# A change to a kernel

A Trainium2 kernel in Tile for eight cores. Each change is traced through the code before it is run; then its result is given, and at the end why.

## The inputs

From the reference program:

~~~python
kernel_name = 'mk_macaron_d1_jaxref_r8_653b6c'
~~~

The reference program's inputs, by name, type and shape, before any split over the cores:

~~~text
L0_attn_x: bfloat16 [16, 256, 256]
L0_attn_weight: bfloat16 [2, 256]
L0_attn_bias: bfloat16 [256]
L0_attn_decay_value: bfloat16 [2, 1]
L0_ffn_SU_ug: bfloat16 [256]
L0_ffn_SU_dp: bfloat16 [1024]
L0_ffn_Wscale_ug: bfloat16 [2048]
L0_ffn_Wscale_dp: bfloat16 [256]
L0_ffn_W_up: bfloat16 [1024, 256]
L0_ffn_W_gate: bfloat16 [1024, 256]
L0_ffn_W_down: bfloat16 [256, 1024]
~~~

## The kernel

This version passes the check below.

~~~python
import numpy as np
from concourse import mybir
F32 = mybir.dt.float32
BF16 = mybir.dt.bfloat16
I32 = mybir.dt.int32
ALU = mybir.AluOpType
ACT = mybir.ActivationFunctionType
AXES = ("core_a", "core_b", "hbm")
GROUP = [list(range(8))]
EPS = 1e-5
def input_shard_spec():
    return {
        "L0_attn_x": (AXES, None, None),
        "L0_ffn_W_up": (AXES, None),
        "L0_ffn_W_gate": (AXES, None),
        "L0_ffn_W_down": (AXES, None),
        "L0_ffn_Wscale_dp": (AXES,),
    }
def _sylvester(n):
    i = np.arange(n)
    bits = np.array([[bin(a & b).count("1") & 1 for b in i] for a in i])
    return (1 - 2 * bits).astype(np.float32)
def _constants():
    import ml_dtypes
    h = _sylvester(128)
    eye = np.eye(128, dtype=np.float32)
    c1 = np.concatenate([eye, eye, -eye, h], axis=1)
    s8 = _sylvester(8)
    c2 = np.zeros((32, 4, 2, 8, 32), dtype=np.float32)
    for d in range(32):
        for jh in range(4):
            for c in range(2):
                c2[d, jh, c, :, d] = s8[:, jh * 2 + c]
    return c1.astype(ml_dtypes.bfloat16), c2.reshape(128, 512).astype(ml_dtypes.bfloat16)
def kernel(tc, ins, outs):
    nc = tc.nc
    out = outs[0]
    x = ins["L0_attn_x"]
    c1_np, c2_np = _constants()
    c1_d = nc.inline_tensor(c1_np, name="c1")
    c2_d = nc.inline_tensor(c2_np, name="c2")
    with (
        tc.sbuf_pool(name="const", bufs=1) as cp,
        tc.sbuf_pool(name="act", bufs=1) as ap,
        tc.sbuf_pool(name="work", bufs=3) as wp,
        tc.psum_pool(name="ps", bufs=1) as pp,
    ):
        c1 = cp.tile([128, 512], BF16, name="c1t")
        wug = cp.tile([128, 2, 256], BF16, name="wug")
        xin = cp.tile([128, 4, 256], BF16, name="xin")
        wdn = cp.tile([128, 2, 128], BF16, name="wdn")
        c2 = cp.tile([128, 2, 256], BF16, name="c2t")
        vec = cp.tile([32, 128], BF16, name="vec")
        ws4 = cp.tile([128, 1], BF16, name="ws4")
        w1b = cp.tile([128, 256], BF16, name="w1b")
        bias = cp.tile([128, 256], BF16, name="biasb")
        dcy = cp.tile([128, 2], BF16, name="dcy")
        nc.sync.dma_start(out=wug[:, 0, :], in_=ins["L0_ffn_W_up"][:, :])
        nc.scalar.dma_start(out=c1[:], in_=c1_d[:, :])
        nc.sync.dma_start(out=wug[:, 1, :], in_=ins["L0_ffn_W_gate"][:, :])
        nc.scalar.dma_start(out=vec[0:2, :], in_=ins["L0_ffn_SU_ug"].rearrange("(r p) -> r p", p=128))
        nc.sync.dma_start(out=xin[:], in_=x.rearrange("b e s -> (b e) s").rearrange("(p t) s -> p t s", p=128))
        nc.gpsimd.dma_start(out=vec[2:18, :], in_=ins["L0_ffn_Wscale_ug"].rearrange("(r p) -> r p", p=128))
        nc.gpsimd.dma_start(out=vec[18:26, :], in_=ins["L0_ffn_SU_dp"].rearrange("(r p) -> r p", p=128))
        nc.gpsimd.dma_start(out=vec[26:28, :], in_=ins["L0_attn_weight"][0, :].rearrange("(r p) -> r p", p=128))
        nc.sync.dma_start(
            out=wdn[:].rearrange("p c l -> p (c l)"),
            in_=ins["L0_ffn_W_down"].rearrange("d (jh jl) -> (d jh) jl", jh=4),
        )
        nc.scalar.dma_start(out=c2[:].rearrange("p c f -> p (c f)"), in_=c2_d[:, :])
        wsd = ins["L0_ffn_Wscale_dp"]
        for d4 in range(1):
            nc.gpsimd.dma_start(out=ws4[:], in_=wsd[:].unsqueeze(1).unsqueeze(2).to_broadcast([32, 4, 1]))
        nc.gpsimd.dma_start(out=dcy[:], in_=ins["L0_attn_decay_value"][:, :].rearrange("a b -> b a").to_broadcast([128, 2]))
        nc.gpsimd.dma_start(out=w1b[:], in_=ins["L0_attn_weight"][1:2, :].to_broadcast([128, 256]))
        nc.gpsimd.dma_start(out=bias[:], in_=ins["L0_attn_bias"][:].unsqueeze(0).to_broadcast([128, 256]))
        eye = c1[:, 0:128]
        had = c1[:, 384:512]
        negh = cp.tile([128, 2], F32, name="negh")
        nc.gpsimd.memset(negh[:], -0.5)
        vps = pp.tile([128, 32], BF16, name="vps", tag="tr", bufs=2)
        nc.tensor.transpose(vps[:, 0:28], vec[0:28, :], c1[0:28, 0:28])
        vt = cp.tile([128, 28], F32, name="vt")
        nc.vector.tensor_copy(vt[:], vps[:, 0:28])
        suv = cp.tile([128, 2], F32, name="suv")
        nc.vector.tensor_scalar(suv[:], vt[:, 0:2], 1.0 / 16.0, None, ALU.mult)
        cvec = cp.tile([128, 8], F32, name="cvec")
        nc.vector.scalar_tensor_tensor(cvec[:], vt[:, 2:10], 0.5 / 32.0, vt[:, 18:26], ALU.mult, ALU.mult)
        t1 = pp.tile([128, 2, 256], F32, name="t1", tag="ug", bufs=3)
        for ug in range(2):
            for kb in range(2):
                nc.tensor.matmul(
                    t1[:, ug, :], lhsT=wug[:, ug, kb * 128 : kb * 128 + 128],
                    rhs=c1[:, kb * 128 : kb * 128 + 256], start=(kb == 0), stop=(kb == 1),
                )
        t1s = cp.tile([128, 2, 256], BF16, name="t1s")
        nc.scalar.copy(t1s[:, 0, :], t1[:, 0, :])
        nc.vector.tensor_copy(t1s[:, 1, :], t1[:, 1, :])
        t2 = pp.tile([128, 2, 2, 128], F32, name="t2", tag="ug", bufs=3)
        nc.tensor.matmul(
            t2[:].rearrange("p u h m -> p (u h m)"), lhsT=had, rhs=t1s[:].rearrange("p u f -> p (u f)"),
            start=True, stop=True,
        )
        mine = [cp.tile([128, 2, 128], BF16, name=f"mine{u}") for u in range(2)]
        for u in (1, 0):
            nc.scalar.activation(mine[u][:, 0, :], t2[:, u, 0, :], ACT.Copy, scale=suv[:, 0:1])
            nc.vector.tensor_scalar(mine[u][:, 1, :], t2[:, u, 1, :], suv[:, 1:2], None, ALU.mult)
        ws4f = cp.tile([128, 1], F32, name="ws4f")
        nc.vector.tensor_copy(ws4f[:], ws4[:])
        c2s = cp.tile([128, 2, 256], BF16, name="c2s")
        nc.vector.tensor_scalar(c2s[:], c2[:], ws4f[:, 0:1], None, ALU.mult)
        d1 = pp.tile([128, 256], F32, name="d1", tag="acc", bufs=2)
        for c in range(2):
            nc.tensor.matmul(d1[:], lhsT=wdn[:, c, :], rhs=c2s[:, c, :], start=(c == 0), stop=(c == 1))
        d1s = cp.tile([128, 256], BF16, name="d1s")
        nc.scalar.copy(d1s[:], d1[:])
        d2 = pp.tile([128, 8, 32], F32, name="d2", tag="acc", bufs=2)
        nc.tensor.matmul(d2[:].rearrange("p i d -> p (i d)"), lhsT=had, rhs=d1s[:], start=True, stop=True)
        mined = cp.tile([128, 8, 32], BF16, name="mined")
        nc.vector.tensor_tensor(mined[:], d2[:], cvec[:].unsqueeze(2).to_broadcast([128, 8, 32]), ALU.mult)
        wall = [cp.tile([128, 8, 2, 128], BF16, name=f"wall{u}") for u in range(2)]
        wdall = cp.tile([128, 8, 8, 32], BF16, name="wdall")
        with tc.collective(replica_groups=GROUP, shared_outs=[wall[0][:], wall[1][:], wdall[:]], sems=3) as cc:
            for u in (1, 0):
                inc = cc.remote_dma_broadcast_einops(
                    wall[u][:].rearrange("p r h l -> p r (h l)"), mine[u][:].rearrange("p h l -> p (h l)"),
                    remote_sem=cc.sems[u], repeat="R p f -> S p R f",
                )
                cc.wait_inc(cc.sems[u], inc, acquire=[wall[u][:]])
            inc = cc.remote_dma_broadcast_einops(
                wdall[:].rearrange("p r i d -> p r (i d)"), mined[:].rearrange("p i d -> p (i d)"),
                remote_sem=cc.sems[2], repeat="R p f -> S p R f",
            )
            cc.wait_inc(cc.sems[2], inc, acquire=[wdall[:]])
        dcl = cp.tile([128, 2], F32, name="dcl")
        nc.gpsimd.tensor_scalar(dcl[:], dcy[:], 0.9, 1.0, ALU.max, ALU.min)
        lnd = cp.tile([128, 2], F32, name="lnd")
        nc.scalar.activation(lnd[:], dcl[:], ACT.Ln)
        wat = cp.tile([128, 2, 256], BF16, name="wat")
        for sb in range(2):
            lo = sb * 128
            w = 256 - lo
            ei = wp.tile([128, 256], I32, name="ei", bufs=2)
            nc.gpsimd.iota(ei[:, 0:w], pattern=[[1, w]], base=0, channel_multiplier=-1)
            ef = wp.tile([128, 256], F32, name="ef", bufs=2)
            nc.gpsimd.tensor_scalar(ef[:, 0:w], ei[:, 0:w], 0.0, None, ALU.max)
            p0 = wp.tile([128, 256], F32, name="p0", bufs=2)
            p1 = wp.tile([128, 256], F32, name="p1", bufs=2)
            nc.scalar.activation(p0[:, 0:w], ef[:, 0:w], ACT.Exp, scale=lnd[:, 0:1])
            nc.scalar.activation(p1[:, 0:w], ef[:, 0:w], ACT.Exp, scale=lnd[:, 1:2])
            nc.gpsimd.tensor_tensor(p1[:, 0:w], p1[:, 0:w], w1b[:, lo:256], ALU.mult)
            nc.vector.scalar_tensor_tensor(
                p0[:, 0:w], p0[:, 0:w], vt[:, 26 + sb : 27 + sb], p1[:, 0:w], ALU.mult, ALU.add
            )
            nc.gpsimd.affine_select(
                wat[:, sb, lo:256], p0[:, 0:w], pattern=[[1, w]], compare_op=ALU.is_ge, fill=0.0,
                base=0, channel_multiplier=-1,
            )
        def layernorm_t(src, tag):
            st = wp.tile([128, 2, 6], F32, name="st")
            mv = wp.tile([128, 2, 2], F32, name="mv")
            ve = wp.tile([128, 2], F32, name="ve")
            rs = wp.tile([128, 2], F32, name="rs")
            xn = wp.tile([128, 2, 256], BF16, name="xn")
            for t in range(2):
                nc.vector.bn_stats(st[:, t, :], src[:, t, :])
                nc.vector.bn_aggr(mv[:, t, :], st[:, t, :])
            nc.vector.tensor_scalar(ve[:], mv[:, :, 1], EPS, None, ALU.add)
            nc.gpsimd.tensor_tensor(rs[:], ve[:], negh[:], ALU.pow)
            for t in range(2):
                nc.vector.tensor_scalar(
                    xn[:, t, :], src[:, t, :], mv[:, t, 0:1], rs[:, t : t + 1], ALU.subtract, ALU.mult
                )
            tp = pp.tile([128, 2, 256], BF16, name="tp", tag="tr", bufs=2)
            for hb in range(2):
                for t in range(2):
                    nc.tensor.transpose(tp[:, hb, t * 128 : t * 128 + 128], xn[:, t, hb * 128 : hb * 128 + 128], eye)
            xt = ap.tile([128, 2, 256], BF16, name="xt", tag="xt", bufs=3)
            nc.scalar.copy(xt[:], tp[:])
            return xt
        def up_gate(xt):
            zs = []
            for m in range(8):
                ps = pp.tile([128, 2, 256], F32, name="ps", tag="ug", bufs=3)
                for ug in (1, 0):
                    for hb in range(2):
                        nc.tensor.matmul(
                            ps[:, ug, :], lhsT=wall[ug][:, m, hb, :], rhs=xt[:, hb, :], start=(hb == 0), stop=(hb == 1)
                        )
                sg = wp.tile([128, 256], BF16, name="sg", bufs=4)
                nc.scalar.activation(sg[:], ps[:, 1, :], ACT.Silu, scale=vt[:, 10 + m : 11 + m])
                z = ap.tile([128, 256], BF16, name="z", tag=f"z{m}", bufs=2)
                nc.vector.tensor_tensor(z[:], ps[:, 0, :], sg[:], ALU.mult)
                zs.append((m, z))
            return zs
        def down(zs, res, dst):
            acc = pp.tile([128, 2, 256], F32, name="acc", tag="acc", bufs=2)
            for t in range(2):
                for n, (ib, z) in enumerate(zs):
                    nc.tensor.matmul(
                        acc[:, t, :], lhsT=z[:, t * 128 : t * 128 + 128], rhs=wdall[:, :, ib, :],
                        start=(n == 0), stop=(n == 7),
                    )
                nc.vector.tensor_tensor(dst[t], acc[:, t, :], res[:, t, :], ALU.add)
        def attention(xt, x1, x2):
            x1b = wp.tile([128, 2, 256], F32, name="x1b", bufs=2)
            for t in range(2):
                nc.gpsimd.tensor_tensor(x1b[:, t, :], x1[:, t, :], bias[:], ALU.add)
            acc = pp.tile([128, 2, 256], F32, name="at", tag="at", bufs=1)
            for t in range(2):
                nc.tensor.matmul(
                    acc[:, t, :], lhsT=xt[:, 0, t * 128 : t * 128 + 128], rhs=wat[:, 0, :], start=True, stop=False
                )
                nc.tensor.matmul(
                    acc[:, t, 128:256], lhsT=xt[:, 1, t * 128 : t * 128 + 128], rhs=wat[:, 1, 128:256],
                    start=False, stop=True,
                )
                nc.vector.tensor_tensor(x2[:, t, :], acc[:, t, :], x1b[:, t, :], ALU.add)
        x1 = [ap.tile([128, 2, 256], F32, name=f"x1{h}") for h in range(2)]
        x2 = [ap.tile([128, 2, 256], F32, name=f"x2{h}") for h in range(2)]
        outv = out.rearrange("b e s -> (b e) s").rearrange("(r p t) s -> p r t s", r=8, p=128, t=4)
        xts = [layernorm_t(xin[:, 2 * h : 2 * h + 2, :], "a") for h in range(2)]
        for h in range(2):
            zs = up_gate(xts[h])
            down(zs, xin[:, 2 * h : 2 * h + 2, :], [x1[h][:, t, :] for t in range(2)])
        for h in range(2):
            xt = layernorm_t(x1[h], "b")
            attention(xt, x1[h], x2[h])
        xts = [layernorm_t(x2[h], "c") for h in range(2)]
        ot = [ap.tile([128, 256], BF16, name=f"ot{t}") for t in range(4)]
        oall = [ap.tile([128, 8, 256], BF16, name=f"oall{t}") for t in range(4)]
        with tc.collective(replica_groups=GROUP, shared_outs=[o[:] for o in oall], sems=4) as cc:
            for h in range(2):
                zs = up_gate(xts[h])
                down(zs, x2[h], [ot[2 * h + t][:] for t in range(2)])
                for t in (2 * h, 2 * h + 1):
                    inc = cc.remote_dma_broadcast_einops(
                        oall[t][:], ot[t][:], remote_sem=cc.sems[t], repeat="R p f -> S p R f"
                    )
                    cc.wait_inc(cc.sems[t], inc, acquire=[oall[t][:]])
                    nc.sync.dma_start(out=outv[:, :, t, :], in_=oall[t][:])
~~~

## The check

Each version is built for the chip and then run in the instruction-level simulator with its race detector on. The run must end, and the outputs must be finite and agree with the reference within bounds. A version can fail by a data race, a semaphore race, a deadlock, NaN or inf, wrong values, a read of memory that it has not written, or a refusal by the build. The simulator fills memory that was never written with NaN and refuses most reads of bytes that still belong to an earlier tile. Tile gives a tile its slot at its first write; tiles of one tag take their slots in the order in which the code first writes them, while other ready work may be reordered; a deadlock over slots is found when the kernel is built. The race detector takes semaphore waits and drains, with what follows from them, as order. Queue order serves between TensorE's matmuls and transposes, except in the row-tile case below; on another engine it does not order a compute instruction's write after an earlier compute instruction's read, whatever the distance. It also counts as data races, when nothing orders them, two engines on one PSUM bank and 32-partition quadrant, reads included; two matmuls from different row tiles of one tiling mode into one bank and quadrant; and two Pool instructions in which different Q7 cores both read or both write the same 16 partitions, the cores being counted from each operand's start partition. A wait on an engine's compute instruction covers its earlier compute instructions. Most reads of SBUF or PSUM bytes last written under another tensor's name are refused, padding included.

## Change 1, to the kernel above

~~~diff
--- before.py
+++ after.py
@@ -2,9 +2,9 @@
 from concourse import mybir
 F32 = mybir.dt.float32
 BF16 = mybir.dt.bfloat16
-I32 = mybir.dt.int32
 ALU = mybir.AluOpType
 ACT = mybir.ActivationFunctionType
+ENG = mybir.EngineType
 AXES = ("core_a", "core_b", "hbm")
 GROUP = [list(range(8))]
 EPS = 1e-5
@@ -23,219 +23,392 @@
 def _constants():
     import ml_dtypes
     h = _sylvester(128)
-    eye = np.eye(128, dtype=np.float32)
-    c1 = np.concatenate([eye, eye, -eye, h], axis=1)
     s8 = _sylvester(8)
     c2 = np.zeros((32, 4, 2, 8, 32), dtype=np.float32)
     for d in range(32):
         for jh in range(4):
             for c in range(2):
                 c2[d, jh, c, :, d] = s8[:, jh * 2 + c]
-    return c1.astype(ml_dtypes.bfloat16), c2.reshape(128, 512).astype(ml_dtypes.bfloat16)
+    return h.astype(ml_dtypes.bfloat16), c2.reshape(128, 512).astype(ml_dtypes.bfloat16)
 def kernel(tc, ins, outs):
     nc = tc.nc
-    out = outs[0]
-    x = ins["L0_attn_x"]
-    c1_np, c2_np = _constants()
-    c1_d = nc.inline_tensor(c1_np, name="c1")
-    c2_d = nc.inline_tensor(c2_np, name="c2")
     with (
         tc.sbuf_pool(name="const", bufs=1) as cp,
         tc.sbuf_pool(name="act", bufs=1) as ap,
         tc.sbuf_pool(name="work", bufs=3) as wp,
         tc.psum_pool(name="ps", bufs=1) as pp,
+        tc.manual_schedule(engines={ENG.PE, ENG.Activation, ENG.DVE, ENG.Pool, ENG.SP}),
     ):
-        c1 = cp.tile([128, 512], BF16, name="c1t")
-        wug = cp.tile([128, 2, 256], BF16, name="wug")
-        xin = cp.tile([128, 4, 256], BF16, name="xin")
-        wdn = cp.tile([128, 2, 128], BF16, name="wdn")
-        c2 = cp.tile([128, 2, 256], BF16, name="c2t")
-        vec = cp.tile([32, 128], BF16, name="vec")
-        ws4 = cp.tile([128, 1], BF16, name="ws4")
-        w1b = cp.tile([128, 256], BF16, name="w1b")
-        bias = cp.tile([128, 256], BF16, name="biasb")
-        dcy = cp.tile([128, 2], BF16, name="dcy")
-        nc.sync.dma_start(out=wug[:, 0, :], in_=ins["L0_ffn_W_up"][:, :])
-        nc.scalar.dma_start(out=c1[:], in_=c1_d[:, :])
-        nc.sync.dma_start(out=wug[:, 1, :], in_=ins["L0_ffn_W_gate"][:, :])
-        nc.scalar.dma_start(out=vec[0:2, :], in_=ins["L0_ffn_SU_ug"].rearrange("(r p) -> r p", p=128))
-        nc.sync.dma_start(out=xin[:], in_=x.rearrange("b e s -> (b e) s").rearrange("(p t) s -> p t s", p=128))
-        nc.gpsimd.dma_start(out=vec[2:18, :], in_=ins["L0_ffn_Wscale_ug"].rearrange("(r p) -> r p", p=128))
-        nc.gpsimd.dma_start(out=vec[18:26, :], in_=ins["L0_ffn_SU_dp"].rearrange("(r p) -> r p", p=128))
-        nc.gpsimd.dma_start(out=vec[26:28, :], in_=ins["L0_attn_weight"][0, :].rearrange("(r p) -> r p", p=128))
-        nc.sync.dma_start(
-            out=wdn[:].rearrange("p c l -> p (c l)"),
-            in_=ins["L0_ffn_W_down"].rearrange("d (jh jl) -> (d jh) jl", jh=4),
+        _body(tc, nc, ins, outs[0], cp, ap, wp, pp)
+def _body(tc, nc, ins, out, cp, ap, wp, pp):
+    x = ins["L0_attn_x"]
+    had_np, c2_np = _constants()
+    had_d = nc.inline_tensor(had_np, name="had")
+    c2_d = nc.inline_tensor(c2_np, name="c2")
+    wg = cp.tile([128, 256], BF16, name="wg")
+    wu = cp.tile([128, 256], BF16, name="wu")
+    had = cp.tile([128, 128], BF16, name="hadt")
+    xin = [cp.tile([128, 2, 256], BF16, name=f"xin{h}") for h in range(2)]
+    su_raw = cp.tile([128, 2], BF16, name="su_raw")
+    wdn = cp.tile([128, 256], BF16, name="wdn")
+    c2 = cp.tile([128, 2, 256], BF16, name="c2t")
+    vec = cp.tile([14, 256], BF16, name="vec")
+    ws4 = cp.tile([128, 1], BF16, name="ws4")
+    w1b = cp.tile([128, 256], BF16, name="w1b")
+    bias = cp.tile([128, 256], BF16, name="biasb")
+    dcy = cp.tile([128, 2], BF16, name="dcy")
+    xv = x.rearrange("b e s -> (b e) s").rearrange("(p t) s -> p t s", p=128)
+    dma = nc.sync.dma_start
+    dma(out=xin[0][:], in_=xv[:, 0:2, :])
+    nc.scalar.dma_start(out=wg[:], in_=ins["L0_ffn_W_gate"][:, :])
+    dma(out=had[:], in_=had_d[:, :])
+    dma(out=su_raw[:], in_=ins["L0_ffn_SU_ug"].rearrange("(h p) -> p h", p=128))
+    dma(out=wu[:], in_=ins["L0_ffn_W_up"][:, :])
+    dma(out=xin[1][:], in_=xv[:, 2:4, :])
+    dma(out=vec[0:8, :], in_=ins["L0_ffn_Wscale_ug"].rearrange("(r p) -> r p", p=256))
+    dma(out=vec[8:12, :], in_=ins["L0_ffn_SU_dp"].rearrange("(r p) -> r p", p=256))
+    dma(out=vec[12:14, :], in_=ins["L0_attn_weight"][:, :])
+    dma(out=wdn[:], in_=ins["L0_ffn_W_down"].rearrange("d (jh jl) -> (d jh) jl", jh=4))
+    dma(out=ws4[:], in_=ins["L0_ffn_Wscale_dp"][:].unsqueeze(1).unsqueeze(2).to_broadcast([32, 4, 1]))
+    dma(out=c2[:].rearrange("p c f -> p (c f)"), in_=c2_d[:, :])
+    dma(out=dcy[:], in_=ins["L0_attn_decay_value"][:, :].rearrange("a b -> b a").to_broadcast([128, 2]))
+    dma(out=w1b[:], in_=ins["L0_attn_weight"][1:2, :].to_broadcast([128, 256]))
+    dma(out=bias[:], in_=ins["L0_attn_bias"][:].unsqueeze(0).to_broadcast([128, 256]))
+    wt = cp.tile([128, 256], BF16, name="wt")
+    nc.vector.memset(wt[:], 1.0)
+    eye = cp.tile([128, 2, 128], BF16, name="eye")
+    nc.gpsimd.affine_select(
+        eye[:, 0, :], wt[:, 0:128], pattern=[[-1, 128]], compare_op=ALU.is_equal, fill=0.0, base=0, channel_multiplier=1
+    )
+    nc.vector.tensor_scalar(eye[:, 1, :], eye[:, 0, :], -1.0, None, ALU.mult)
+    ident = eye[:, 0, :]
+    negh = cp.tile([128, 4], F32, name="negh")
+    nc.gpsimd.memset(negh[:], -0.5)
+    lnp = cp.tile([128, 2], F32, name="lnp")
+    nc.gpsimd.iota(lnp[:], pattern=[[0, 2]], base=0, channel_multiplier=-1, allow_small_or_imprecise_dtypes=True)
+    warm = pp.tile([128, 256], F32, name="warm", tag="acc", bufs=2)
+    for _ in range(14):
+        nc.tensor.matmul(warm[:], lhsT=wt[:, 0:128], rhs=wt[:], start=True, stop=True)
+    class Norm:
+        def __init__(self, src):
+            self.src = src
+            self.xt = ap.tile([128, 2, 256], BF16, name="xt", tag="xt", bufs=3)
+            self.mv, self.rs, self.nb, self.xn = [None] * 2, [None] * 2, [None] * 2, [None] * 2
+        def stats(self, t):
+            st = wp.tile([128, 6], F32, name="st", bufs=4)
+            mv = wp.tile([128, 2], F32, name="mv", bufs=4)
+            rs = wp.tile([128, 1], F32, name="rs", bufs=4)
+            nc.vector.bn_stats(st[:], self.src(t))
+            nc.vector.bn_aggr(mv[:], st[:])
+            ve = wp.tile([128, 1], F32, name="ve", bufs=4)
+            nc.gpsimd.tensor_scalar(ve[:], mv[:, 1:2], EPS, None, ALU.add)
+            nc.gpsimd.tensor_tensor(rs[:], ve[:], negh[:, 0:1], ALU.pow)
+            self.mv[t], self.rs[t] = mv, rs
+        def neg(self, t):
+            nb = wp.tile([128, 1], F32, name="nb", bufs=4)
+            nc.gpsimd.tensor_scalar(nb[:], self.mv[t][:, 0:1], self.rs[t][:, 0:1], -1.0, ALU.mult, ALU.mult)
+            self.nb[t] = nb
+        def apply(self, t, eng):
+            xn = wp.tile([128, 256], BF16, name="xn", bufs=4)
+            if eng == "dve":
+                nc.vector.tensor_scalar(
+                    xn[:], self.src(t), self.mv[t][:, 0:1], self.rs[t][:, 0:1], ALU.subtract, ALU.mult
+                )
+            else:
+                nc.scalar.activation(
+                    xn[:], self.src(t), ACT.Identity, scale=self.rs[t][:, 0:1], bias=self.nb[t][:, 0:1]
+                )
+            self.xn[t] = xn
+        def trans(self, t, eng):
+            tp = pp.tile([128, 2, 128], BF16, name="tp", tag="tr", bufs=2)
+            for hb in range(2):
+                nc.tensor.transpose(tp[:, hb, :], self.xn[t][:, hb * 128 : hb * 128 + 128], ident)
+            dst = self.xt[:, :, t * 128 : t * 128 + 128]
+            if eng == "dve":
+                nc.vector.tensor_copy(dst, tp[:])
+            else:
+                nc.scalar.copy(dst, tp[:])
+    n1a = Norm(lambda t: xin[0][:, t, :])
+    n1a.stats(0)
+    suf = cp.tile([128, 2], F32, name="suf")
+    def fold(w, name, tag):
+        t1 = pp.tile([128, 256], F32, name=f"t1{name}", tag=tag, bufs=2)
+        nc.tensor.matmul(
+            t1[:], lhsT=w[:, 0:128], rhs=ident.unsqueeze(1).to_broadcast([128, 2, 128]), start=True, stop=False
         )
-        nc.scalar.dma_start(out=c2[:].rearrange("p c f -> p (c f)"), in_=c2_d[:, :])
-        wsd = ins["L0_ffn_Wscale_dp"]
-        for d4 in range(1):
-            nc.gpsimd.dma_start(out=ws4[:], in_=wsd[:].unsqueeze(1).unsqueeze(2).to_broadcast([32, 4, 1]))
-        nc.gpsimd.dma_start(out=dcy[:], in_=ins["L0_attn_decay_value"][:, :].rearrange("a b -> b a").to_broadcast([128, 2]))
-        nc.gpsimd.dma_start(out=w1b[:], in_=ins["L0_attn_weight"][1:2, :].to_broadcast([128, 256]))
-        nc.gpsimd.dma_start(out=bias[:], in_=ins["L0_attn_bias"][:].unsqueeze(0).to_broadcast([128, 256]))
-        eye = c1[:, 0:128]
-        had = c1[:, 384:512]
-        negh = cp.tile([128, 2], F32, name="negh")
-        nc.gpsimd.memset(negh[:], -0.5)
-        vps = pp.tile([128, 32], BF16, name="vps", tag="tr", bufs=2)
-        nc.tensor.transpose(vps[:, 0:28], vec[0:28, :], c1[0:28, 0:28])
-        vt = cp.tile([128, 28], F32, name="vt")
-        nc.vector.tensor_copy(vt[:], vps[:, 0:28])
-        suv = cp.tile([128, 2], F32, name="suv")
-        nc.vector.tensor_scalar(suv[:], vt[:, 0:2], 1.0 / 16.0, None, ALU.mult)
-        cvec = cp.tile([128, 8], F32, name="cvec")
-        nc.vector.scalar_tensor_tensor(cvec[:], vt[:, 2:10], 0.5 / 32.0, vt[:, 18:26], ALU.mult, ALU.mult)
-        t1 = pp.tile([128, 2, 256], F32, name="t1", tag="ug", bufs=3)
-        for ug in range(2):
-            for kb in range(2):
-                nc.tensor.matmul(
-                    t1[:, ug, :], lhsT=wug[:, ug, kb * 128 : kb * 128 + 128],
-                    rhs=c1[:, kb * 128 : kb * 128 + 256], start=(kb == 0), stop=(kb == 1),
-                )
-        t1s = cp.tile([128, 2, 256], BF16, name="t1s")
-        nc.scalar.copy(t1s[:, 0, :], t1[:, 0, :])
-        nc.vector.tensor_copy(t1s[:, 1, :], t1[:, 1, :])
-        t2 = pp.tile([128, 2, 2, 128], F32, name="t2", tag="ug", bufs=3)
         nc.tensor.matmul(
-            t2[:].rearrange("p u h m -> p (u h m)"), lhsT=had, rhs=t1s[:].rearrange("p u f -> p (u f)"),
-            start=True, stop=True,
+            t1[:], lhsT=w[:, 128:256], rhs=eye[:].rearrange("p a b -> p (a b)"), start=False, stop=True
         )
-        mine = [cp.tile([128, 2, 128], BF16, name=f"mine{u}") for u in range(2)]
-        for u in (1, 0):
-            nc.scalar.activation(mine[u][:, 0, :], t2[:, u, 0, :], ACT.Copy, scale=suv[:, 0:1])
-            nc.vector.tensor_scalar(mine[u][:, 1, :], t2[:, u, 1, :], suv[:, 1:2], None, ALU.mult)
+        t1s = cp.tile([128, 256], BF16, name=f"t1s{name}")
+        nc.scalar.copy(t1s[:], t1[:])
+        t2 = pp.tile([128, 2, 64, 2], F32, name=f"t2{name}", tag=tag, bufs=2)
+        nc.tensor.matmul(t2[:].rearrange("p h l c -> p (h l c)"), lhsT=had[:], rhs=t1s[:], start=True, stop=True)
+        return t2
+    mine = {(u, c): cp.tile([128, 64, 2], BF16, name=f"mine{u}{c}") for u in "gu" for c in range(2)}
+    wall = {(u, c): cp.tile([128, 8, 64, 2], BF16, name=f"wall{u}{c}") for u in "gu" for c in range(2)}
+    mined = cp.tile([128, 8, 32], BF16, name="mined")
+    wdall = cp.tile([128, 8, 8, 32], BF16, name="wdall")
+    def evac_piece(t2, key, eng):
+        m = mine[key]
+        c = key[1]
+        if eng == "dve":
+            nc.vector.tensor_tensor(
+                m[:].rearrange("p l h -> p h l"), t2[:, :, :, c], suf[:].unsqueeze(2).to_broadcast([128, 2, 64]), ALU.mult
+            )
+        else:
+            for hb in range(2):
+                nc.scalar.activation(m[:, :, hb], t2[:, hb, :, c], ACT.Copy, scale=suf[:, hb : hb + 1])
+    def lhs(u, c, k, hb):
+        return wall[(u, c)][:, 2 * k : 2 * k + 2, :, hb].rearrange("p r l -> p (r l)")
+    t2g = fold(wg, "g", "g")
+    n1a.stats(1)
+    nc.vector.tensor_scalar(suf[:], su_raw[:], 1.0 / 16.0, None, ALU.mult)
+    evac_piece(t2g, ("g", 0), "dve")
+    evac_piece(t2g, ("g", 1), "act")
+    shared = [wall[k][:] for k in wall] + [wdall[:]]
+    with tc.collective(replica_groups=GROUP, shared_outs=shared, sems=5) as cc:
+        def send(i, dst, src):
+            inc = cc.remote_dma_broadcast_einops(dst, src, remote_sem=cc.sems[i], repeat="R p f -> S p R f")
+            cc.wait_inc(cc.sems[i], inc, acquire=[dst])
+        def send_piece(i, key):
+            send(i, wall[key][:].rearrange("p r l h -> p r (l h)"), mine[key][:].rearrange("p l h -> p (l h)"))
+        send_piece(0, ("g", 0))
+        send_piece(1, ("g", 1))
+        t2u = fold(wu, "u", "u")
+        n1a.apply(0, "dve")
+        n1a.trans(0, "act")
+        n1a.apply(1, "dve")
+        n1a.trans(1, "act")
+        evac_piece(t2u, ("u", 0), "dve")
+        evac_piece(t2u, ("u", 1), "act")
+        send_piece(2, ("u", 0))
+        send_piece(3, ("u", 1))
+        vps = pp.tile([128, 4, 16], BF16, name="vps", tag="tr", bufs=2)
+        vv = vec[:].rearrange("r (l c) -> r c l", c=2)
+        for c in range(2):
+            nc.tensor.transpose(vps[:, c, 0:14], vv[:, c, :], ident[0:14, 0:14])
+        for b in range(2):
+            nc.tensor.transpose(vps[:, 2 + b, 0:14], vec[:, b * 128 : b * 128 + 128], ident[0:14, 0:14])
+        vt = cp.tile([128, 4, 14], F32, name="vt")
+        nc.vector.tensor_copy(vt[:], vps[:, :, 0:14])
         ws4f = cp.tile([128, 1], F32, name="ws4f")
-        nc.vector.tensor_copy(ws4f[:], ws4[:])
+        nc.gpsimd.tensor_copy(ws4f[:], ws4[:])
         c2s = cp.tile([128, 2, 256], BF16, name="c2s")
-        nc.vector.tensor_scalar(c2s[:], c2[:], ws4f[:, 0:1], None, ALU.mult)
-        d1 = pp.tile([128, 256], F32, name="d1", tag="acc", bufs=2)
-        for c in range(2):
-            nc.tensor.matmul(d1[:], lhsT=wdn[:, c, :], rhs=c2s[:, c, :], start=(c == 0), stop=(c == 1))
-        d1s = cp.tile([128, 256], BF16, name="d1s")
-        nc.scalar.copy(d1s[:], d1[:])
-        d2 = pp.tile([128, 8, 32], F32, name="d2", tag="acc", bufs=2)
-        nc.tensor.matmul(d2[:].rearrange("p i d -> p (i d)"), lhsT=had, rhs=d1s[:], start=True, stop=True)
-        mined = cp.tile([128, 8, 32], BF16, name="mined")
-        nc.vector.tensor_tensor(mined[:], d2[:], cvec[:].unsqueeze(2).to_broadcast([128, 8, 32]), ALU.mult)
-        wall = [cp.tile([128, 8, 2, 128], BF16, name=f"wall{u}") for u in range(2)]
-        wdall = cp.tile([128, 8, 8, 32], BF16, name="wdall")
-        with tc.collective(replica_groups=GROUP, shared_outs=[wall[0][:], wall[1][:], wdall[:]], sems=3) as cc:
-            for u in (1, 0):
-                inc = cc.remote_dma_broadcast_einops(
-                    wall[u][:].rearrange("p r h l -> p r (h l)"), mine[u][:].rearrange("p h l -> p (h l)"),
-                    remote_sem=cc.sems[u], repeat="R p f -> S p R f",
-                )
-                cc.wait_inc(cc.sems[u], inc, acquire=[wall[u][:]])
-            inc = cc.remote_dma_broadcast_einops(
-                wdall[:].rearrange("p r i d -> p r (i d)"), mined[:].rearrange("p i d -> p (i d)"),
-                remote_sem=cc.sems[2], repeat="R p f -> S p R f",
+        nc.gpsimd.tensor_scalar(c2s[:], c2[:], ws4f[:, 0:1], None, ALU.mult)
+        cvec = cp.tile([128, 4, 2], F32, name="cvec")
+        nc.vector.scalar_tensor_tensor(
+            cvec[:].rearrange("p k c -> p c k"), vt[:, 0:2, 0:4], 0.5 / 32.0, vt[:, 0:2, 8:12], ALU.mult, ALU.mult
+        )
+        def fold_down_1():
+            d1 = pp.tile([128, 256], F32, name="d1", tag="acc", bufs=2)
+            wv = wdn[:].rearrange("p (l c) -> p c l", c=2)
+            for c in range(2):
+                nc.tensor.matmul(d1[:], lhsT=wv[:, c, :], rhs=c2s[:, c, :], start=(c == 0), stop=(c == 1))
+            d1s = cp.tile([128, 256], BF16, name="d1s")
+            nc.scalar.copy(d1s[:], d1[:])
+            return d1s
+        def fold_down_2(d1s):
+            d2 = pp.tile([128, 8, 32], F32, name="d2", tag="acc", bufs=2)
+            nc.tensor.matmul(d2[:].rearrange("p i d -> p (i d)"), lhsT=had[:], rhs=d1s[:], start=True, stop=True)
+            nc.vector.tensor_tensor(
+                mined[:], d2[:], cvec[:].rearrange("p k c -> p (k c)").unsqueeze(2).to_broadcast([128, 8, 32]), ALU.mult
             )
-            cc.wait_inc(cc.sems[2], inc, acquire=[wdall[:]])
-        dcl = cp.tile([128, 2], F32, name="dcl")
-        nc.gpsimd.tensor_scalar(dcl[:], dcy[:], 0.9, 1.0, ALU.max, ALU.min)
-        lnd = cp.tile([128, 2], F32, name="lnd")
-        nc.scalar.activation(lnd[:], dcl[:], ACT.Ln)
+            send(4, wdall[:].rearrange("p r i d -> p r (i d)"), mined[:].rearrange("p i d -> p (i d)"))
         wat = cp.tile([128, 2, 256], BF16, name="wat")
-        for sb in range(2):
-            lo = sb * 128
-            w = 256 - lo
-            ei = wp.tile([128, 256], I32, name="ei", bufs=2)
-            nc.gpsimd.iota(ei[:, 0:w], pattern=[[1, w]], base=0, channel_multiplier=-1)
-            ef = wp.tile([128, 256], F32, name="ef", bufs=2)
-            nc.gpsimd.tensor_scalar(ef[:, 0:w], ei[:, 0:w], 0.0, None, ALU.max)
-            p0 = wp.tile([128, 256], F32, name="p0", bufs=2)
-            p1 = wp.tile([128, 256], F32, name="p1", bufs=2)
-            nc.scalar.activation(p0[:, 0:w], ef[:, 0:w], ACT.Exp, scale=lnd[:, 0:1])
-            nc.scalar.activation(p1[:, 0:w], ef[:, 0:w], ACT.Exp, scale=lnd[:, 1:2])
-            nc.gpsimd.tensor_tensor(p1[:, 0:w], p1[:, 0:w], w1b[:, lo:256], ALU.mult)
-            nc.vector.scalar_tensor_tensor(
-                p0[:, 0:w], p0[:, 0:w], vt[:, 26 + sb : 27 + sb], p1[:, 0:w], ALU.mult, ALU.add
-            )
-            nc.gpsimd.affine_select(
-                wat[:, sb, lo:256], p0[:, 0:w], pattern=[[1, w]], compare_op=ALU.is_ge, fill=0.0,
-                base=0, channel_multiplier=-1,
-            )
-        def layernorm_t(src, tag):
-            st = wp.tile([128, 2, 6], F32, name="st")
-            mv = wp.tile([128, 2, 2], F32, name="mv")
-            ve = wp.tile([128, 2], F32, name="ve")
-            rs = wp.tile([128, 2], F32, name="rs")
-            xn = wp.tile([128, 2, 256], BF16, name="xn")
-            for t in range(2):
-                nc.vector.bn_stats(st[:, t, :], src[:, t, :])
-                nc.vector.bn_aggr(mv[:, t, :], st[:, t, :])
-            nc.vector.tensor_scalar(ve[:], mv[:, :, 1], EPS, None, ALU.add)
-            nc.gpsimd.tensor_tensor(rs[:], ve[:], negh[:], ALU.pow)
-            for t in range(2):
-                nc.vector.tensor_scalar(
-                    xn[:, t, :], src[:, t, :], mv[:, t, 0:1], rs[:, t : t + 1], ALU.subtract, ALU.mult
-                )
-            tp = pp.tile([128, 2, 256], BF16, name="tp", tag="tr", bufs=2)
-            for hb in range(2):
-                for t in range(2):
-                    nc.tensor.transpose(tp[:, hb, t * 128 : t * 128 + 128], xn[:, t, hb * 128 : hb * 128 + 128], eye)
-            xt = ap.tile([128, 2, 256], BF16, name="xt", tag="xt", bufs=3)
-            nc.scalar.copy(xt[:], tp[:])
-            return xt
-        def up_gate(xt):
-            zs = []
-            for m in range(8):
-                ps = pp.tile([128, 2, 256], F32, name="ps", tag="ug", bufs=3)
-                for ug in (1, 0):
+        def attn_weights():
+            sq = cp.tile([128, 8, 2], F32, name="sq")
+            nc.gpsimd.tensor_scalar(sq[:, 0, :], dcy[:], 0.9, 1.0, ALU.max, ALU.min)
+            inv = cp.tile([128, 2], F32, name="inv")
+            nc.gpsimd.tensor_tensor(inv[:], sq[:, 0, :], lnp[:], ALU.pow)
+            pw = cp.tile([128, 2, 256], F32, name="pw")
+            nc.gpsimd.memset(pw[:, :, 0:1], 1.0)
+            for k in range(8):
+                n = 1 << k
+                nc.gpsimd.tensor_tensor(
+                    pw[:, :, n : 2 * n], pw[:, :, 0:n], sq[:, k, :].unsqueeze(2).to_broadcast([128, 2, n]), ALU.mult
+                )
+                if k < 7:
+                    nc.gpsimd.tensor_tensor(sq[:, k + 1, :], sq[:, k, :], sq[:, k, :], ALU.mult)
+            for sb in range(2):
+                lo = sb * 128
+                w = 256 - lo
+                p1 = wp.tile([128, 256], F32, name="p1", bufs=2)
+                u0 = wp.tile([128, 1], F32, name="u0", bufs=2)
+                nc.gpsimd.tensor_tensor(u0[:], inv[:, 0:1], vt[:, 2 + sb, 12:13], ALU.mult)
+                nc.gpsimd.tensor_scalar(p1[:, 0:w], pw[:, 1, 0:w], inv[:, 1:2], None, ALU.mult)
+                nc.gpsimd.tensor_tensor(p1[:, 0:w], p1[:, 0:w], w1b[:, lo:256], ALU.mult)
+                nc.vector.scalar_tensor_tensor(
+                    p1[:, 0:w], pw[:, 0, 0:w], u0[:, 0:1], p1[:, 0:w], ALU.mult, ALU.add
+                )
+                nc.gpsimd.affine_select(
+                    wat[:, sb, lo:256], p1[:, 0:w], pattern=[[1, w]], compare_op=ALU.is_ge, fill=0.0,
+                    base=0, channel_multiplier=-1,
+                )
+        tiles = [(n >> 2, n & 3) for n in range(8)]
+        class Ffn:
+            def __init__(self, xt, res, dst, last=False):
+                self.xt, self.res, self.dst = xt, res, dst
+                self.sg, self.z = [None] * 4, [None] * 4
+                self.acc = None
+            def pair(self, u, p):
+                ps = pp.tile([128, 2, 256], F32, name="ps", tag=u, bufs=2)
+                for j in range(2):
+                    c, k = tiles[2 * p + j]
                     for hb in range(2):
                         nc.tensor.matmul(
-                            ps[:, ug, :], lhsT=wall[ug][:, m, hb, :], rhs=xt[:, hb, :], start=(hb == 0), stop=(hb == 1)
+                            ps[:, j, :], lhsT=lhs(u, c, k, hb), rhs=self.xt[:, hb, :], start=(hb == 0), stop=(hb == 1)
                         )
-                sg = wp.tile([128, 256], BF16, name="sg", bufs=4)
-                nc.scalar.activation(sg[:], ps[:, 1, :], ACT.Silu, scale=vt[:, 10 + m : 11 + m])
-                z = ap.tile([128, 256], BF16, name="z", tag=f"z{m}", bufs=2)
-                nc.vector.tensor_tensor(z[:], ps[:, 0, :], sg[:], ALU.mult)
-                zs.append((m, z))
-            return zs
-        def down(zs, res, dst):
-            acc = pp.tile([128, 2, 256], F32, name="acc", tag="acc", bufs=2)
-            for t in range(2):
-                for n, (ib, z) in enumerate(zs):
+                return ps
+            def G(self, p):
+                ps = self.pair("g", p)
+                sg = wp.tile([128, 2, 256], BF16, name="sg", bufs=3)
+                for j in range(2):
+                    c, k = tiles[2 * p + j]
+                    nc.scalar.activation(sg[:, j, :], ps[:, j, :], ACT.Silu, scale=vt[:, c, 4 + k : 5 + k])
+                self.sg[p] = sg
+            def U(self, p):
+                self.ups = self.pair("u", p)
+                self.up_p = p
+            def M(self):
+                z = ap.tile([128, 2, 256], BF16, name="z", tag=f"z{self.up_p}", bufs=2)
+                nc.vector.tensor_tensor(z[:], self.ups[:], self.sg[self.up_p][:], ALU.mult)
+                self.z[self.up_p] = z
+            def D(self, t, lo=0, hi=256):
+                if self.acc is None:
+                    self.acc = pp.tile([128, 2, 256], F32, name="acc", tag="acc", bufs=2)
+                for n in range(8):
+                    c, k = tiles[n]
                     nc.tensor.matmul(
-                        acc[:, t, :], lhsT=z[:, t * 128 : t * 128 + 128], rhs=wdall[:, :, ib, :],
-                        start=(n == 0), stop=(n == 7),
+                        self.acc[:, t, lo:hi], lhsT=self.z[n >> 1][:, n & 1, t * 128 : t * 128 + 128],
+                        rhs=wdall[:, lo // 32 : hi // 32, 2 * k + c, :], start=(n == 0), stop=(n == 7),
                     )
-                nc.vector.tensor_tensor(dst[t], acc[:, t, :], res[:, t, :], ALU.add)
-        def attention(xt, x1, x2):
-            x1b = wp.tile([128, 2, 256], F32, name="x1b", bufs=2)
-            for t in range(2):
-                nc.gpsimd.tensor_tensor(x1b[:, t, :], x1[:, t, :], bias[:], ALU.add)
-            acc = pp.tile([128, 2, 256], F32, name="at", tag="at", bufs=1)
-            for t in range(2):
+                nc.vector.tensor_tensor(self.dst(t)[:, lo:hi], self.acc[:, t, lo:hi], self.res(t)[:, lo:hi], ALU.add)
+        class Attn:
+            def __init__(self, x1, x2):
+                self.x1, self.x2 = x1, x2
+                self.xb = [None] * 2
+                self.acc = None
+            def bias(self, t):
+                xb = wp.tile([128, 256], F32, name="xb", bufs=3)
+                nc.gpsimd.tensor_tensor(xb[:], self.x1[t][:], bias[:], ALU.add)
+                self.xb[t] = xb
+            def run(self, t, xt):
+                if self.acc is None:
+                    self.acc = pp.tile([128, 2, 256], F32, name="at", tag="acc", bufs=2)
                 nc.tensor.matmul(
-                    acc[:, t, :], lhsT=xt[:, 0, t * 128 : t * 128 + 128], rhs=wat[:, 0, :], start=True, stop=False
+                    self.acc[:, t, :], lhsT=xt[:, 0, t * 128 : t * 128 + 128], rhs=wat[:, 0, :], start=True, stop=False
                 )
                 nc.tensor.matmul(
-                    acc[:, t, 128:256], lhsT=xt[:, 1, t * 128 : t * 128 + 128], rhs=wat[:, 1, 128:256],
+                    self.acc[:, t, 128:256], lhsT=xt[:, 1, t * 128 : t * 128 + 128], rhs=wat[:, 1, 128:256],
                     start=False, stop=True,
                 )
-                nc.vector.tensor_tensor(x2[:, t, :], acc[:, t, :], x1b[:, t, :], ALU.add)
-        x1 = [ap.tile([128, 2, 256], F32, name=f"x1{h}") for h in range(2)]
-        x2 = [ap.tile([128, 2, 256], F32, name=f"x2{h}") for h in range(2)]
-        outv = out.rearrange("b e s -> (b e) s").rearrange("(r p t) s -> p r t s", r=8, p=128, t=4)
-        xts = [layernorm_t(xin[:, 2 * h : 2 * h + 2, :], "a") for h in range(2)]
-        for h in range(2):
-            zs = up_gate(xts[h])
-            down(zs, xin[:, 2 * h : 2 * h + 2, :], [x1[h][:, t, :] for t in range(2)])
-        for h in range(2):
-            xt = layernorm_t(x1[h], "b")
-            attention(xt, x1[h], x2[h])
-        xts = [layernorm_t(x2[h], "c") for h in range(2)]
-        ot = [ap.tile([128, 256], BF16, name=f"ot{t}") for t in range(4)]
-        oall = [ap.tile([128, 8, 256], BF16, name=f"oall{t}") for t in range(4)]
-        with tc.collective(replica_groups=GROUP, shared_outs=[o[:] for o in oall], sems=4) as cc:
-            for h in range(2):
-                zs = up_gate(xts[h])
-                down(zs, x2[h], [ot[2 * h + t][:] for t in range(2)])
-                for t in (2 * h, 2 * h + 1):
-                    inc = cc.remote_dma_broadcast_einops(
-                        oall[t][:], ot[t][:], remote_sem=cc.sems[t], repeat="R p f -> S p R f"
-                    )
-                    cc.wait_inc(cc.sems[t], inc, acquire=[oall[t][:]])
-                    nc.sync.dma_start(out=outv[:, :, t, :], in_=oall[t][:])
+                nc.vector.tensor_tensor(self.x2[t][:], self.acc[:, t, :], self.xb[t][:], ALU.add)
+        x1 = [[ap.tile([128, 256], F32, name=f"x1{h}{t}") for t in range(2)] for h in range(2)]
+        x2 = [[ap.tile([128, 256], F32, name=f"x2{h}{t}") for t in range(2)] for h in range(2)]
+        ot = [[ap.tile([128, 256], BF16, name=f"ot{h}{t}") for t in range(2)] for h in range(2)]
+        n1b = Norm(lambda t: xin[1][:, t, :])
+        n2 = [Norm(lambda t, h=h: x1[h][t][:]) for h in range(2)]
+        n3 = [Norm(lambda t, h=h: x2[h][t][:]) for h in range(2)]
+        at = [Attn(x1[h], x2[h]) for h in range(2)]
+        f1 = [
+            Ffn(n.xt, lambda t, h=h: xin[h][:, t, :], lambda t, h=h: x1[h][t][:]) for h, n in ((0, n1a), (1, n1b))
+        ]
+        f2 = [Ffn(n3[h].xt, lambda t, h=h: x2[h][t][:], lambda t, h=h: ot[h][t][:]) for h in range(2)]
+        f = f1[0]
+        f.G(0)
+        n1b.stats(0)
+        f.G(1)
+        n1b.stats(1)
+        n1b.neg(1)
+        d1s = fold_down_1()
+        f.U(0)
+        f.M()
+        f.G(2)
+        fold_down_2(d1s)
+        n1b.apply(0, "dve")
+        f.U(1)
+        n1b.apply(1, "act")
+        f.M()
+        f.G(3)
+        n1b.trans(0, "act")
+        f.U(2)
+        f.M()
+        n1b.trans(1, "dve")
+        attn_weights()
+        f.U(3)
+        f.M()
+        def phase(f, h, body):
+            n2h, ath, n3h = n2[h], at[h], n3[h]
+            f.G(0)
+            f.G(1)
+            n2h.apply(0, "dve")
+            f.U(0)
+            f.M()
+            f.G(2)
+            n2h.trans(0, "act")
+            n2h.neg(1)
+            n2h.apply(1, "act")
+            f.U(1)
+            f.M()
+            n2h.trans(1, "act")
+            ath.run(0, n2h.xt)
+            n3h.stats(0)
+            f.G(3)
+            ath.run(1, n2h.xt)
+            n3h.stats(1)
+            f.U(2)
+            f.M()
+            n3h.apply(0, "dve")
+            f.U(3)
+            f.M()
+            n3h.trans(0, "act")
+            n3h.neg(1)
+            n3h.apply(1, "act")
+        for t in range(2):
+            f1[0].D(t)
+            n2[0].stats(t)
+            at[0].bias(t)
+        phase(f1[1], 0, None)
+        f1[1].D(0)
+        n3[0].trans(1, "act")
+        n2[1].stats(0)
+        at[1].bias(0)
+        f1[1].D(1)
+        n2[1].stats(1)
+        at[1].bias(1)
+    outv = out.rearrange("b e s -> (b e) s").rearrange("(r p t) s -> p r t s", r=8, p=128, t=4)
+    pieces = [(0, 0, 0, 256), (0, 1, 0, 256), (1, 0, 0, 256), (1, 1, 0, 128), (1, 1, 128, 256)]
+    oall = [ap.tile([128, 8, hi - lo], BF16, name=f"oall{i}") for i, (h, t, lo, hi) in enumerate(pieces)]
+    with tc.collective(replica_groups=GROUP, shared_outs=[o[:] for o in oall], sems=5) as cc:
+        def emit(i):
+            h, t, lo, hi = pieces[i]
+            inc = cc.remote_dma_broadcast_einops(
+                oall[i][:], ot[h][t][:, lo:hi], remote_sem=cc.sems[i], repeat="R p f -> S p R f"
+            )
+            cc.wait_inc(cc.sems[i], inc, acquire=[oall[i][:]])
+            nc.sync.dma_start(out=outv[:, :, 2 * h + t, lo:hi], in_=oall[i][:])
+        phase(f2[0], 1, None)
+        f2[0].D(0)
+        n3[1].trans(1, "act")
+        emit(0)
+        f2[0].D(1)
+        emit(1)
+        f = f2[1]
+        f.G(0)
+        f.G(1)
+        f.U(0)
+        f.M()
+        f.G(2)
+        f.U(1)
+        f.M()
+        f.G(3)
+        f.U(2)
+        f.M()
+        f.U(3)
+        f.M()
+        f.D(0)
+        emit(2)
+        f.D(1, 0, 128)
+        emit(3)
+        f.D(1, 128, 256)
+        emit(4)
~~~

### Trace

1. The hunks in order.
 - Header: `I32` goes and `ENG` comes. `_constants` returns only `h` and `c2`.
 - `kernel` wraps `_body` in `tc.manual_schedule` over five engines.
 - Loads: new tiles `wg`, `wu`, `had`, `xin[h]`, `su_raw`, and `vec` as [14,256]. Nearly all go on `nc.sync`.
 - On-chip `eye`, `lnp` and `warm` are added.
 - `Norm` works per 128-token tile (tags `xt`, `tr`). `fold` uses tags `g` and `u`.
 - The weight gather is split into four pieces plus `wdall`, with 5 semaphores.
 - `attn_weights` takes powers by doubling.
 - `Ffn`, `Attn` and `phase` interleave the layers. The output goes in five pieces with 5 semaphores.

2. PSUM space. The tags are `acc`, `tr`, `g` and `u`, each with `bufs=2`. The largest tile, [128,2,256] F32, is 2048 bytes, which is one bank. That makes 4*2 = 8 banks, exactly the eight that exist. The old `at` tag is gone, so nothing exceeds the limit.

3. Do the `acc` slots deadlock under a fixed order? First writes come as `warm`(0), `d1`(1), `d2`(0), `f1[0].acc`(1), `at[0]`(0), `f1[1].acc`(1), `at[1]`(0), `f2[0].acc`(1), `f2[1].acc`(0).
 - `d2` needs `warm` finished; it has no reader.
 - `f1[1].acc` needs the second DVE add of `f1[0].D`, issued before `phase`.
 - `f2[1].acc` needs `at[1].run(1)`, inside the phase before it.
 Each release precedes its taker in code order on every queue.

4. The `xt` tag has 3 slots and six tiles created early. The slot is taken at first write, in the order n1a, n1b, n2[0], n3[0], n2[1], n3[1].
 - n3[0] is first written after `f.U(3)` of the first phase and needs n1a, last read by `f1[0].U(3)`.
 - n2[1] needs n2[0], last read by `at[0].run(1)`.
 - n3[1] needs n1b, last read by `f1[1].U(3)`.
 All come earlier, although the tile() calls stand in another order.

5. Other rotating tags.
 - `sg` has 3: G0, G1, U0/M0, G2, U1/M1, then G3 takes slot 0, freed by M0.
 - `z{p}` has 2, and every D precedes the third user.
 - `mv`, `rs` and `xn` have 4. n2[1].stats(0) takes n2[0]'s slot, whose apply ran in `phase`.
 - `xb` has 3: at[1].bias(1) takes the slot at[0].run(0) freed.
 - `g`: t1g, t2g, G0, G1. G1 waits for both evacuations of t2g, which come before it.
 No cycle appears.

6. Is the new hidden-unit order consistent? A rank holds unit m = 2l+c, and `t2` is [p,h,l,c]. `lhs` takes ranks 2k and 2k+1 with row step 128 = 64*2, so `(r l)` merges into one stride of 2. Output row p = 64r'+l is unit 256k+128r'+2l+c = 256k+2p+c. `vt[p,c,r]` = vec[r,2p+c], so gate scale `vt[:, c, 4+k]` is that same unit. For n=0, (c,k)=(0,0); n=5 gives (1,1); n=7 gives (1,3). They agree.

7. The down fold. The input index is jh*256+2l+c and the output 256k+2p+c'. The Sylvester sign splits by bits into s8[2k+c', 2jh+c] * h[p,l], which matches `c2`, `wv[:, c, :]` and `had`. `cvec` flattens as 2k+c, and `D` reads `wdall[..., 2*k + c, :]`. The last piece reads 4:8 of the rank axis for columns 128:256. It closes.

8. `fold`: the first matmul gives [W0,W0] and the second adds [W1,-W1], as the old `eye, eye, -eye` did. The 3-D rhs against a 2-D output has the same element count of 256. `su_raw[p,h]` is SU_ug[h*128+p], what the old transposed rows held.

9. Attention weights. `sq[k]` is d^(2^k). Trip k=0 writes column 1, k=3 writes 8:16, and k=7 writes 128:256. `inv` = d^(-p), since `lnp` = -p. At d=0.9 the largest is 0.9^-127, near 6.5e5, and pw[255] is near 2e-12; both are normal in fp32. The product is d^(j-p), and `affine_select` zeroes j<p. `vt[:, 2+sb, 12]` is weight row 0 at s, and `w1b` is row 1 at t. Unwritten `wat[:,1,0:128]` is not read.

10. Could `start=True` lose a sum? The PSUM page of the Trainium skill says it clears bits, not data. In `pair`, j=0 has its two matmuls before j=1 starts. In `D(1,128,256)` the earlier half is complete. In `run`, t=1 starts after t=0 stops. No group is open when another starts.

11. Bank conflicts. `evac_piece` reads `t2g` on DVE and then ACT, and `D(1)` writes a bank whose first half DVE reads. These are same-tile accesses in one bank, which Tile's bank tracker orders across engines. `manual_schedule` fixes order; nothing printed removes the semaphores.

12. Operands. `nb` is formed before each `apply(1,"act")`: `n1b.neg(1)`, `n2h.neg(1)` and `n3h.neg(1)` all stand earlier. Pool touches only SBUF and every operand starts at partition 0, so cores match. The bf16 transposes write 14 or 128 elements, even counts at 32-byte starts, so pairs land whole. `vps` columns 14:16 are unread. `ident[0:14,0:14]` fits `vec`.

13. DMA: `su_raw` has a last dim stepping 128 elements. The Trainium skill's DMA page calls that one descriptor per element, a cost; 256 elements are far under the limit. Can HWDGE carry loads moved from Pool? It cannot cast, yet `SU_ug` and `x` already came through HWDGE into bf16 tiles, and the old `vec` mixed those rows; a common bf16 dtype is likely.

14. Semaphores. Sends 0 to 4 use distinct entries, each waited once with its own `inc` and `acquire=[dst]`. Every core sends i before waiting on i, so in-order queues meet no cross-core cycle. `emit(3)` and `emit(4)` read disjoint halves of `ot[1][1]`, each written by its own `D` before.

15. Forecast: no fault was found. The riskiest accesses are the strided `lhs` views of `wall` and the early waits in a fixed order. They are closed by `acquire=[dst]` and by code order releasing every slot first. What remains is a builder refusal over the strided load or a moved dtype.

Verdict before the run: it passes the check (chance of passing: 79 in 100).

### Result

The version passed the check.

## Why change 1 passed

A near version was refused by the build:

~~~text
AssertionError: tensor_scalar on nc.gpsimd: op0=add and op1=pow must each be one of bypass, add, subtract, mult, max, min, is_equal, is_gt, is_ge, is_le, is_lt, the Pool engine's TENSOR_SCALAR op set (neuron-cc: NCC_IXCG966 "Instruction engine check failed (Pool)"; a bit-vector op pair is a Vector-engine-only form there, NCC_IBIR766). not_equal and the bit-vector ops run on nc.vector.tensor_scalar; divide, pow, mod and abs_max on neither engine's tensor_scalar
~~~

From that version to this one:

~~~diff
--- before.py
+++ after.py
@@ -101,5 +101,7 @@
             nc.vector.bn_stats(st[:], self.src(t))
             nc.vector.bn_aggr(mv[:], st[:])
-            nc.gpsimd.tensor_scalar(rs[:], mv[:, 1:2], EPS, -0.5, ALU.add, ALU.pow)
+            ve = wp.tile([128, 1], F32, name="ve", bufs=4)
+            nc.gpsimd.tensor_scalar(ve[:], mv[:, 1:2], EPS, None, ALU.add)
+            nc.gpsimd.tensor_tensor(rs[:], ve[:], negh[:, 0:1], ALU.pow)
             self.mv[t], self.rs[t] = mv, rs
         def neg(self, t):
~~~

The place that could most easily have broken is the Pool power that makes `rs`. The near version computed it as `nc.gpsimd.tensor_scalar(rs[:], mv[:, 1:2], EPS, -0.5, ALU.add, ALU.pow)`, and the build refused it. The message gives the rule: each op of a Pool `tensor_scalar` must be in a list that has `add` but not `pow`, and `pow` belongs to neither engine's `tensor_scalar`.

The passing version keeps `ALU.add` in a `tensor_scalar` writing `ve`. It raises to the power with `nc.gpsimd.tensor_tensor(rs[:], ve[:], negh[:, 0:1], ALU.pow)`, the form the kernel before the change already used. `negh` is filled by `nc.gpsimd.memset(negh[:], -0.5)` before the first `stats`, so the exponent is written.

The other new Pool `tensor_scalar` calls use `mult`, `max` and `min`, all in the list. The new power in `attn_weights`, `nc.gpsimd.tensor_tensor(inv[:], sq[:, 0, :], lnp[:], ALU.pow)`, is also a `tensor_tensor`.

`ve` rotates over `bufs=4` like its neighbours, and its only reader is the next Pool instruction. The fixed order holds as well: `acc`, `tr`, `g` and `u` with `bufs=2` fill the eight PSUM banks, and each earlier tile's last use is issued before the tile that takes its slot.

On a chip. No chip run of this version is shown, and a pass in the simulator leaves that open.

The trace in hindsight. The forecast was right. The steps that decided it are 3 to 5 on slots under the fixed order, 6 and 7 on the unit permutation, and 14 on semaphores; recounted, they hold. Step 12 is the one that should have met the near version's fault: it checked Pool operands for memory and start partition and never listed the ops, so `ALU.pow` went untested against the form that carries it.

Step 13 rested on a guess about the dtype of the loads moved from Pool ("a common bf16 dtype is likely"); the result settles that the build accepts them, the strided `su_raw` load included. Step 11 rested on `manual_schedule` leaving Tile's semaphores in place, which no printed line shows; the run reported no race. Steps 14 and 15 speak of `cc.wait_inc` as a wait standing in a queue. It only declares the count that will arrive, and by default it holds no engine; this core's later reads and writes of the buffers in `acquire=` are among what waits. Their conclusion of no cross-core cycle still holds.

To carry over. When a rewrite moves or fuses arithmetic on the Pool engine, check each ALU op against the set allowed for that instruction form: here `pow` is refused in `tensor_scalar` and accepted in `tensor_tensor`.
